# A change to a kernel

A Trainium2 kernel in raw Bass. Each change is traced through the code before it is run; then its result is given, and at the end why.

## The inputs

From the reference program:

~~~python
kernel_name = 'mk_early_fusion_d1_tok_img1024_r4_b84700'
~~~

The reference program's inputs, by name, type and shape:

~~~text
x: float32 [32, 3, 96, 96]
txt: float32 [32, 32, 256]
L0_tok_W: float32 [256, 768]
L0_tok_b: float32 [256]
L0_tok_class_token: float32 [1, 1, 256]
L0_tok_pos_embedding: float32 [1, 37, 256]
L0_attn_wq_lat: float32 [256, 64]
L0_attn_wk_lat: float32 [256, 64]
L0_attn_wv_lat: float32 [256, 64]
L0_attn_wq_heads: float32 [64, 256]
L0_attn_wk_heads: float32 [64, 256]
L0_attn_wv_heads: float32 [64, 256]
L0_attn_w_proj: float32 [256, 256]
L0_attn_b_proj: float32 [256]
L0_ffn_ln_g: float32 [256]
L0_ffn_ln_b: float32 [256]
L0_ffn_bn_g: float32 [256]
L0_ffn_bn_b: float32 [256]
L0_ffn_bn_mean: float32 [256]
L0_ffn_bn_var: float32 [256]
L0_ffn_Wr: float32 [256, 8]
L0_ffn_br: float32 [8]
L0_ffn_W_down: float32 [8, 256, 64]
L0_ffn_b_down: float32 [8, 64]
L0_ffn_W_up: float32 [8, 64, 256]
L0_ffn_b_up: float32 [8, 256]
~~~

## The kernel

This version passes the check below. Parts that the changes do not touch are left out, as marked.

~~~python
from contextlib import ExitStack
import numpy as np
import concourse.bass as bass
from concourse import mybir
ALU = mybir.AluOpType
ACT = mybir.ActivationFunctionType
F32 = mybir.dt.float32
BF16 = mybir.dt.bfloat16
I32 = mybir.dt.int32
U32 = mybir.dt.uint32
AX_X = mybir.AxisListType.X
ds = bass.ds
P = 128
B = 32
NPATCH, NTXT = 36, 32
T = 1 + NPATCH + NTXT
TP = T + 1
C = 256
KC = C // P
KX = 3 * 16 * 16 // P
RT = 4
NPT, NTT = NPATCH // RT, NTXT // RT
# ... lines 23 to 52 stand in the diff
        h0c = sb("h0c", [B, C])
        xT = sb("xT", [P, KC, B * TP])
# ... lines 55 to 61 stand in the diff
        wlqv = sb("wlqv", [P, KC, P])
        wlk = sb("wlk", [P, KC, P])
        whq = sb("whq", [LAT, C])
        whk = sb("whk", [LAT, C])
        whv = sb("whv", [P, C])
        latqv = sb("latqv", [P, GN])
        latk = sb("latk", [P, GN])
        wp = sb("wp", [P, KC, C])
        bp = sb("bp", [P, C])
        tokb = sb("tokb", [P, C])
# ... lines 72 to 81 left out
        wsel = sb("wsel", [P, G, WPK])
        hid = sb("hid", [HID + 1, G, T])
        xh = sb("xh", [P, 3, 2, C])
        xhc = sb("xhc", [B, C])
        st = sb("st", [P, 3, 2, 6])
        mv = sb("mv", [P, 3, 2, 2])
        sd = sb("sd", [P, 3, 2])
        rs = sb("rs", [P, 3, 2])
        ytile = sb("ytile", [P, 2, KC, P])
        h1 = sb("h1", [P, 2, C])
        zh = sb("zh", [P, 2, C])
        area = sb("area", [P, KX * C + 3 * KX * P + NPT * C])
# ... lines 94 to 107 stand in the diff
        ntop = sb("ntop", [B, 1])
        ex = sb("ex", [B, EXPERTS])
        exs = sb("exs", [B, 1])
        exr = sb("exr", [B, 1])
        pr = sb("pr", [B, EXPERTS])
        ptop = sb("ptop", [B, 8])
        pidx = sb("pidx", [B, 8], U32)
        gate_col = sb("gate_col", [B, P])
        idx_col = sb("idx_col", [B, 1])
        gate = sb("gate", [P, B])
        idx = sb("idx", [1, B], I32)
# ... lines 119 to 128 stand in the diff
        cls_dve, cls_sqrt, cls_x, bn_dve = sem("cls_dve"), sem("cls_sqrt"), sem("cls_x"), sem("bn_dve")
# ... lines 130 to 145 stand in the diff
            def load_patch(j, t):
                sp.dma_start(xin[:, t, :, :], patches[j, :, :, :]).then_inc(l_x[t], 16)
            load_patch(0, 0)
            sp.dma_start(wt[:, KX // 2:KX, :], wtok[:, KX // 2:KX, :]).then_inc(l_wt, 16)
            load_patch(1, 1)
            load_patch(2, 2)
            sp.dma_start(tokb[:, :], tok_b).then_inc(l_tokb, 16)
            sp.dma_start(posb, pos_rows).then_inc(l_pos, 16)
            for j in range(3, NPT):
                sp.wait_ge(patch_mm, j - 2)
                load_patch(j, j % 3)
            sp.dma_start(wall[:, :, :], experts).then_inc(l_wall, 16)
            with sp.Fori(0, NG) as i:
                sp.wait_ge(out_done, i * G + G)
                sp.dma_start(out[ds(i, 1), :, :].rearrange("o p n -> (o p) n"),
                             oT[:, ds(i, 1), :, :].rearrange("p o k n -> p (o k n)")).then_inc(stored, 16)
            sp.wait_ge(stored, 16 * NG)
        @block.gpsimd
        def _(pool):
            pool.memset(ident[:, :], 0.0).then_inc(consts, 1)
            pool.memset(ident_bf[:, :], 0.0).then_inc(consts, 1)
            pool.memset(head_of_row[:, :], 1.0).then_inc(consts, 1)
            pool.memset(seq_of_row[:, :], 1.0).then_inc(consts, 1)
# ... lines 169 to 175 stand in the diff
                pool.affine_select(out=m[:, :], in_=m[:, :], compare_op=ALU.is_ge, fill=0.0, base=0,
                                   pattern=[[-per, cnt]], channel_multiplier=1).then_inc(consts, 1)
                pool.wait_ge(consts, IDENTITIES + 1 + 2 * n)
                pool.affine_select(out=m[:, :], in_=m[:, :], compare_op=ALU.is_ge, fill=0.0, base=per - 1,
                                   pattern=[[per, cnt]], channel_multiplier=-1).then_inc(consts, 1)
            pad = xT[:, :, :].rearrange("p k (b t) -> p k b t", t=TP)[:, :, :, T:TP]
            pool.memset(pad, 0.0).then_inc(consts, 1)
            pool.wait_ge(l_pos, 16)
# ... lines 184 to 218 stand in the diff
                                 y4[:, :, :, ds(1 + j * RT, RT)]).then_inc(ytile_cp, 1)
            pool.wait_ge(yT_cp, B)
            gather_ytile(0, 0)
            gather_ytile(1, 1)
            with pool.Fori(1, NT // 2) as i:
                for t in range(2):
                    pool.wait_ge(proj_mm, i * 2 + t)
                    gather_ytile(i * 2 + t, t)
            pool.wait_ge(proj_mm, NT)
            gather_ytile(NT - 1, 0)
            pool.wait_ge(l_wall, 16)
            pool.wait_ge(r_dve, 11)
            def pick(b, t):
                e = pool.value_load(idx[0:1, ds(b, 1)], min_val=0, max_val=EXPERTS - 1)
                pool.tensor_copy(wsel[:, t:t + 1, :], wall[:, ds(e, 1), :]).then_inc(wsel_cp, 1)
            for t in range(G):
                pick(t, t)
            with pool.Fori(1, NG) as i:
                for t in range(G):
                    pool.wait_ge(up_mm, i * G + t - G + 1)
                    pick(i * G + t, t)
        @block.scalar
        def _(act):
            act.dma_start(wt[:, 0:KX // 2, :], wtok[:, 0:KX // 2, :]).then_inc(l_wt, 16)
            act.dma_start(h0c[:, :], cls_tok).then_inc(l_cls, 16)
            act.dma_start(xhc[:, :], pos_cls).then_inc(l_cls, 16)
            act.dma_start(colp[:, :, :], cols).then_inc(l_cols, 16)
# ... lines 246 to 252 stand in the diff
            act.dma_start(whk[:, :], w_heads_k).then_inc(l_wattn, 16)
            act.dma_start(whv[LAT:P, :], w_heads_v).then_inc(l_wattn, 16)
            act.dma_start(wp[:, :, :], w_proj).then_inc(l_wproj, 16)
            act.dma_start(bp[:, :], b_proj).then_inc(l_wproj, 16)
            x4 = xT[:, :, :].rearrange("p k (b t) -> p k b t", t=TP)
            act.wait_ge(consts, FILLED)
            act.wait_ge(bn_dve, 1)
            act.activation(bn_tmp[:, :], bn_scale[:, :], ACT.Sqrt).then_inc(cls_sqrt, 1)
            act.wait_ge(cls_dve, 3)
            act.activation(sd[0:B, 0, 0:1], mv[0:B, 0, 0, 1:2], ACT.Sqrt, bias=eps_col[0:B, :]).then_inc(cls_sqrt, 1)
            act.wait_ge(xpose_a, 1)
            act.copy(x4[:, :, :, 0:1].rearrange("p k b o -> p k (b o)"),
                     ps[:, 6, 0:KC * B].rearrange("p (k b) -> p k b", k=KC)).then_inc(xT_done, 1)
            def evac_tiles(j, t, with_txt=True):
                act.wait_ge(xpose_a, j + 2)
                for u, at in ((0, 1), (1, 1 + NPATCH)):
                    if u and not with_txt:
                        continue
                    last = act.copy(
                        x4[:, :, :, j * RT + at:(j + 1) * RT + at],
# ... lines 273 to 278 left out
            for j in range(NPT):
                deviations(j, j % 3)
                if j:
                    evac_tiles(j - 1, (j - 1) % 3)
            evac_tiles(NPT - 1, (NPT - 1) % 3, with_txt=False)
            def latqv_out(g, first=False):
                act.wait_ge(latqv_mm, g + 1)
                if not first:
                    act.wait_ge(q_mm, g)
# ... lines 288 to 328 stand in the diff
            r4 = h1T[:, :, :].rearrange("p k (b t) -> p k b t", t=TP)
            def deviation_c(n, s, rows):
                act.wait_ge(aggr_c, n + 1)
                act.activation(sd[0:rows, s, 0:1], mv[0:rows, s, 0, 1:2], ACT.Sqrt, bias=eps2_col[0:rows, :],
                               scale=1.0 + EPS).then_inc(sqrt_c, 1)
            def evac_c(n, s, at, cnt):
                act.wait_ge(xpose_c, n + 1)
                for k in range(KC):
                    act.activation(z4[:, k, :, ds(at, cnt)],
# ... lines 338 to 340 left out
                src = ps[:, 6 + s, 0:KC * B * cnt].rearrange("p (k b s) -> p k b s", k=KC, s=cnt)
                if cnt == 1:
                    act.copy(r4[:, :, :, 0], src[:, :, :, 0]).then_inc(h1T_cp, 1)
                else:
                    act.copy(r4[:, :, :, ds(at, cnt)], src).then_inc(h1T_cp, 1)
# ... lines 346 to 348 left out
            with act.Fori(0, (NT - 3) // 2) as i:
# ... lines 350 to 357 left out
            act.activation(ex[:, :], lg[:, :], ACT.Exp, bias=ntop[:, :], accum_out=exs[:, :]).then_inc(r_act, 1)
            act.wait_ge(hid_ones, 1)
            def relu(b, t, first=False):
                act.wait_ge(down_mm, b + 1)
                if not first:
                    act.wait_ge(up_mm, b - G + 1)
                act.activation(hid[0:HID, t, :], ps[0:HID, t % 2, 0:T], ACT.Relu,
                               bias=wsel[0:HID, t, WPK - 1:WPK]).then_inc(relu_done, 1)
            for t in range(G):
                relu(t, t, first=True)
            with act.Fori(1, NG) as i:
                for t in range(G):
                    relu(i * G + t, t)
        @block.tensor
        def _(pe):
            pe.wait_ge(consts, IDENTITIES)
            pe.wait_ge(cls_x, 1)
            for k in range(KC):
                last = nc.tensor.transpose(ps[:, 6, k * B:(k + 1) * B], xhc[:, k * P:(k + 1) * P],
                                           ident[0:B, 0:B])
            last.then_inc(xpose_a, 1)
            def products(j, t, turn, first=False):
# ... lines 380 to 382 left out
                for k in range(KX):
                    last = nc.tensor.matmul(ps[:, t, 0:C], xin[:, t, k, :], wt[:, k, :], start=(k == 0),
                                            stop=(k == KX - 1))
                last.then_inc(patch_mm, 1)
            def transposes(j, t, first=False, with_txt=True):
# ... lines 388 to 390 left out
                for u in range(2 if with_txt else 1):
                    for k in range(KC):
                        c = (2 * u + k) * P
                        last = nc.tensor.transpose(ps[:, 3 + t, c:c + P], xh[:, t, u, k * P:(k + 1) * P],
                                                   ident[:, :])
                last.then_inc(xpose_a, 1)
            pe.wait_ge(l_wt, 32)
            for j in range(NPT):
# ... lines 399 to 401 left out
            transposes(NPT - 1, (NPT - 1) % 3, with_txt=False)
            def latents(g, first=False):
                cols_ = ds(g * GN, GN)
# ... lines 405 to 416 left out
            def heads(g, first=False):
                pe.wait_ge(latqv_cp, g + 1)
                for u in range(2):
                    if not first:
                        pe.wait_ge((v_cpd, v_cpa)[u], g)
                    for w in range(2):
                        s = 2 * u + w
                        last = nc.tensor.matmul(ps[0:TP, 6 + u, w * C:(w + 1) * C],
                                                latqv[LAT:P, s * TP:(s + 1) * TP], whv[LAT:P, :],
                                                start=True, stop=True)
                    last.then_inc(v_mm, 1)
                if not first:
                    pe.wait_ge(q_cp, g)
# ... lines 430 to 434 left out
                if not first:
                    pe.wait_ge(k_cp, g)
                for k in range(KC):
                    last = nc.tensor.matmul(ps[:, 4 + k, 0:GN], whk[:, k * P:(k + 1) * P], latk[0:LAT, :],
                                            start=True, stop=True)
                last.then_inc(k_mm, 1)
            pe.wait_ge(l_wattn, 16 * 5)
            pe.wait_ge(xT_done, NPT + 1)
            pe.wait_ge(consts, PADDING)
            latents(0, first=True)
            latents(1)
            heads(0, first=True)
            with pe.Fori(1, NG - 1) as i:
# ... lines 448 to 524 stand in the diff
                if not cls:
                    pe.wait_ge(ytile_cp, n)
                for k in range(KC):
                    lhsT = y4[:, k, :, 0] if cls else ytile[:, 1 - s, k, :]
                    last = nc.tensor.matmul(ps[0:rows, s, 0:C], lhsT, wp[:, k, :], start=(k == 0),
                                            stop=(k == KC - 1))
                last.then_inc(proj_mm, 1)
            def ln2_out(n, s, cls=False, end=False):
                rows = B if cls else P
                pe.wait_ge(zh_done, n + 1)
                for k in range(KC):
                    nc.tensor.transpose(ps[:, 2 + s, k * rows:(k + 1) * rows], zh[0:rows, s, k * P:(k + 1) * P],
                                        ident[0:rows, 0:rows])
                for k in range(KC):
                    nc.tensor.transpose(ps[:, 6 + s, k * rows:(k + 1) * rows], h1[0:rows, s, k * P:(k + 1) * P],
                                        ident[0:rows, 0:rows])
                for k in range(KC):
                    last = nc.tensor.matmul(ps[:, 4 + k, 0:B], zh[0:rows, s, k * P:(k + 1) * P],
                                            ident[0:B, 0:B] if cls else seq_of_row[:, :], start=cls, stop=end,
                                            skip_group_check=True)
                last.then_inc(xpose_c, 1)
            pe.wait_ge(yT_cp, B)
            pe.wait_ge(l_wproj, 32)
# ... lines 548 to 558 left out
            with pe.Fori(1, (NT - 3) // 2) as i:
# ... lines 560 to 564 left out
            ln2_out(NT, NT % 2, end=True)
# ... lines 566 to 571 left out
            nc.tensor.matmul(ps[:, 4, 0:B], gate_col[:, :], ident[0:B, 0:B], start=True, stop=True)
            nc.tensor.matmul(ps[0:1, 5, 0:B], idx_col[:, :], ident[0:B, 0:B], start=True, stop=True)\
                .then_inc(r_bcast, 1)
            def down(b, t):
                for k in range(KC):
                    last = nc.tensor.matmul(ps[0:HID, t % 2, 0:T], wsel[:, t, k * HID:(k + 1) * HID],
                                            zT[:, k, ds(b * TP, T)], start=(k == 0), stop=(k == KC - 1))
# ... lines 579 to 585 left out
            def ffn_step(b, t, first=False, end=False):
                if not end:
# ... lines 588 to 592 left out
                if not end:
                    down(b + 2, (t + 2) % G)
# ... lines 595 to 598 left out
            for b in range(G):
                ffn_step(b, b, first=(b < 2))
            with pe.Fori(1, NG - 1) as i:
                for t in range(G):
                    ffn_step(i * G + t, t)
            for b in range(B - G, B):
                ffn_step(b, b % G, end=(b + 2 >= B))
        @block.vector
        def _(dve):
            nc.vector.memset(hid[HID:HID + 1, :, :], 1.0).then_inc(hid_ones, 1)
            dve.wait_ge(l_cols, 48)
            nc.vector.tensor_scalar(bn_scale[:, :], colp[:, 5, :], EPS, None, ALU.add).then_inc(bn_dve, 1)
            dve.wait_ge(cls_sqrt, 1)
            nc.vector.reciprocal(bn_scale[:, :], bn_tmp[:, :]).then_inc(bn_dve, 1)
            dve.wait_ge(bn_dve, 2)
            nc.vector.tensor_tensor(bn_scale[:, :], bn_scale[:, :], colp[:, 2, :], ALU.mult).then_inc(bn_dve, 1)
            nc.vector.tensor_tensor(zs_shift[:, :], colp[:, 1, :], colp[:, 4, :], ALU.subtract).then_inc(bn_dve, 1)
            dve.wait_ge(bn_dve, 4)
            nc.vector.scalar_tensor_tensor(zs_scale[:, :], bn_scale[:, :], 1.0 / T, colp[:, 0, :], ALU.mult,
                                           ALU.mult).then_inc(bn_dve, 1)
            nc.vector.tensor_tensor(bn_tmp[:, :], zs_shift[:, :], bn_scale[:, :], ALU.mult).then_inc(bn_dve, 1)
# ... lines 620 to 628 left out
            nc.vector.reciprocal(rs[0:B, 0, 0:1], sd[0:B, 0, 0:1]).then_inc(cls_dve, 1)
            dve.wait_ge(cls_dve, 4)
            nc.vector.tensor_scalar(xhc[:, :], h0c[:, :], mv[0:B, 0, 0, 0:1], rs[0:B, 0, 0:1], ALU.subtract,
                                    ALU.mult).then_inc(cls_x, 1)
            def ln1(j, t, first=False, with_txt=True):
                nu = 2 if with_txt else 1
                if with_txt:
                    nc.vector.bn_stats(st[:, t, 1, :], h0[:, j + NPT, :])
                dve.wait_ge(patch_mm, j + 1)
                nc.vector.tensor_tensor(h0[:, j, :], ps[:, t, 0:C], posb[:, j, :], ALU.add).then_inc(h_added, 1)
# ... lines 639 to 645 left out
                nc.vector.reciprocal(rs[:, t, 0:nu], sd[:, t, 0:nu]).then_inc(recip_a, 1)
# ... lines 647 to 649 left out
                for u in range(nu):
                    last = nc.vector.tensor_scalar(xh[:, t, u, :], h0[:, j + u * NPT, :], mv[:, t, u, 0:1], rs[:, t, u:u + 1],
                                                   ALU.subtract, ALU.mult)
                last.then_inc(norm_a, 1)
            dve.wait_ge(cls_x, 1)
            dve.wait_ge(l_txt, 16)
            dve.wait_ge(posb_done, 1)
            for j in range(NPT):
                ln1(j, j % 3, first=(j < 3), with_txt=(j < NTT))
            def latk_out(g, first=False):
                dve.wait_ge(latk_mm, g + 1)
                if not first:
                    dve.wait_ge(k_mm, g)
# ... lines 663 to 719 stand in the diff
                dve.wait_ge(proj_mm, n + 1)
                nc.vector.tensor_tensor(h1[0:rows, s, :], ps[0:rows, s, 0:C], old, ALU.add).then_inc(h1_done, 1)
            def take_stats(n, s, rows=P):
                dve.wait_ge(h1_done, n + 1)
                nc.vector.bn_stats(st[0:rows, s, 0, :], h1[0:rows, s, :]).then_inc(stats_c, 1)
            def merge_stats(s, rows=P):
                nc.vector.bn_aggr(mv[0:rows, s, 0, :], st[0:rows, s, 0, :]).then_inc(aggr_c, 1)
            def invert(n, s, rows=P):
                dve.wait_ge(sqrt_c, n + 1)
                nc.vector.reciprocal(rs[0:rows, s, 0:1], sd[0:rows, s, 0:1]).then_inc(recip_c, 1)
            def standardise(n, s, rows=P):
                dve.wait_ge(recip_c, n + 1)
                nc.vector.tensor_scalar(zh[0:rows, s, :], h1[0:rows, s, :], mv[0:rows, s, 0, 0:1],
                                        rs[0:rows, s, 0:1], ALU.subtract, ALU.mult).then_inc(zh_done, 1)
# ... lines 734 to 746 left out
            with dve.Fori(0, (NT - 3) // 2) as i:
# ... lines 748 to 757 left out
            for k in range(KC):
                last = nc.vector.tensor_scalar(zbn[:, k, :], ps[:, 4 + k, 0:B], zs_scale[:, k:k + 1],
                                               zs_shift[:, k:k + 1], ALU.mult, ALU.add)
# ... lines 761 to 766 left out
            nc.vector.tensor_scalar(ntop[:, :], top[:, 0:1], -1.0, None, ALU.mult).then_inc(r_dve, 1)
            dve.wait_ge(r_act, 1)
            nc.vector.reciprocal(exr[:, :], exs[:, :]).then_inc(r_dve, 1)
            dve.wait_ge(r_dve, 5)
            nc.vector.tensor_scalar(pr[:, :], ex[:, :], exr[:, 0:1], None, ALU.mult).then_inc(r_dve, 1)
# ... lines 772 to 777 left out
            nc.vector.tensor_copy(gate_col[:, :], ptop[:, 0:1].to_broadcast([B, P])).then_inc(r_dve, 1)
# ... lines 779 to 781 left out
            def finish(b, g, t):
                dve.wait_ge(up_mm, b + 1)
                nc.vector.scalar_tensor_tensor(
                    oT[:, ds(g, 1), :, t * T:(t + 1) * T].rearrange("p o k n -> p (o k) n"),
                    ps[:, 2 + t % 2, 0:KC * T].rearrange("p (k n) -> p k n", k=KC), gate[:, ds(b, 1)],
                    h1T[:, :, ds(b * TP, T)], ALU.mult, ALU.add).then_inc(out_done, 1)
            dve.wait_ge(h1T_cp, NT + 1)
            dve.wait_ge(r_dve, 12)
            with dve.Fori(0, NG) as i:
                for t in range(G):
                    finish(i * G + t, i, t)
_OUT = (NG, P, KC * G * T)
def kernel(**inputs):
    import concourse.bacc as bacc
    from concourse.bass_utils import run_bass_kernel_spmd as run
    a = {k: np.asarray(v) for k, v in inputs.items()}
    con = np.ascontiguousarray
    x = a["x"].reshape(B, 3, 6, 16, 6, 16).transpose(0, 2, 4, 1, 3, 5).reshape(B, NPT, RT, KX, P)
    patches = x.transpose(1, 4, 3, 0, 2).reshape(NPT, P, KX, P)
    tiled = lambda w: w.reshape(-1, P, w.shape[-1]).transpose(1, 0, 2)
    pos = a["L0_tok_pos_embedding"][0]
    pos_rows = np.broadcast_to(pos[1:1 + NPATCH].reshape(NPT, RT, C).transpose(1, 0, 2), (B, RT, NPT, C))
    rows = lambda r, n: np.broadcast_to(r.reshape(1, -1), (n, r.size))
    col = lambda r: r.reshape(KC, P).T
    up_ = np.zeros((EXPERTS, P, C), np.float32)
    up_[:, 0:HID] = a["L0_ffn_W_up"]
    up_[:, HID] = a["L0_ffn_b_up"]
# ... lines 809 to 818 stand in the diff
        pos_rows=pos_rows.reshape(P, NPT, C), tok_b=rows(a["L0_tok_b"], P),
        cls_tok=rows(a["L0_tok_class_token"], B), pos_cls=rows(pos[0], B),
        w_lat_qv=tiled(np.concatenate([a["L0_attn_wq_lat"], a["L0_attn_wv_lat"]], 1)),
        w_lat_k=tiled(np.concatenate([a["L0_attn_wk_lat"]] * 2, 1)), w_heads_q=a["L0_attn_wq_heads"], w_heads_k=a["L0_attn_wk_heads"],
# ... lines 823 to 830 stand in the diff
    out = nc.dram_tensor("out_rows", _OUT, F32, kind="ExternalOutput").ap()
    early_fusion(nc, *args, out)
    r = run(nc, [arrays], core_ids=[0])
    got = np.asarray(r.results[0]["out_rows"])
    got = got.reshape(NG, P, KC, G, T).transpose(0, 3, 4, 2, 1)
    return con(got.reshape(B, T, C))
~~~

## The check

Each version is built for the chip and then run in the instruction-level simulator with its race detector on. The run must end, and the outputs must be finite and agree with the reference within bounds. A version can fail by a data race, a semaphore race, a deadlock, NaN or inf, wrong values, a read of memory that it has not written, or a refusal by the build. The simulator fills memory that was never written with NaN and refuses most reads of bytes that still belong to an earlier tile.

## Change 1, to the kernel above

~~~diff
--- before.py
+++ after.py
@@ -23,30 +23,26 @@
 NT = NPT + NTT
 HEADS, HD, LAT = 16, 16, 64
 HH = P // HD
-QB, NQ = 14, TP // 14
-ROWS = HH * QB
+HQ = 4
+HC = HQ * TP
+VS = P // HQ
 G = 4
 GN = G * TP
 NG = B // G
 EXPERTS, HID = 8, 64
-VW = HD + 1
 EPS = 1e-5
 NEG = -1e30
 WPK = KC * HID + C + 1
-def width(i):
-    return QB * (i + 1)
-def offset(i):
-    return QB * i * (i + 1)
 def early_fusion(nc, patches, wtok, txt, pos_rows, tok_b, cls_tok, pos_cls, w_lat_qv, w_lat_k, w_heads_q,
-                 w_heads_k, w_heads_v, w_proj, b_proj, cols, w_router, b_router, experts, causal, out):
+                 w_heads_k, w_heads_v, w_proj, b_proj, cols, w_router, b_router, experts, out):
     with ExitStack() as ctx:
         def sb(name, shape, dt=F32):
             return ctx.enter_context(nc.sbuf_tensor(name, shape, dt))
         def sem(name):
             return ctx.enter_context(nc.semaphore(name))
         ident = sb("ident", [P, P])
-        ident_bf = sb("ident_bf", [ROWS, ROWS], BF16)
-        mask = sb("mask", [ROWS, offset(NQ)], BF16)
+        ident_bf = sb("ident_bf", [TP, TP], BF16)
+        mask = sb("mask", [TP, HQ, TP], BF16)
         head_of_row = sb("head_of_row", [P, HH])
         seq_of_row = sb("seq_of_row", [P, B])
         h0 = sb("h0", [P, NT, C])
@@ -55,7 +51,7 @@
         qT = sb("qT", [P, KC, B * TP])
         kT = sb("kT", [P, KC, B * TP])
         yT = sb("yT", [P, KC, B * TP])
-        v = sb("v", [TP, B, HEADS, VW])
+        v = sb("v", [TP, B, C])
         zT, h1T = xT, qT
         oT = kT[:, :, :].rearrange("p k n -> p (k n)")[:, 0:NG * KC * G * T]\
             .rearrange("p (g k n) -> p g k n", g=NG, k=KC)
@@ -94,14 +90,23 @@
         wt = area[:, 0:KX * C].rearrange("p (k n) -> p k n", k=KX)
         xin = area[:, KX * C:KX * C + 3 * KX * P].rearrange("p (s k n) -> p s k n", s=3, k=KX)
         posb = area[:, KX * C + 3 * KX * P:].rearrange("p (j n) -> p j n", j=NPT)
-        n_q, n_d, n_p = 2 * HEADS * TP, 2 * 2 * NQ * TP, 2 * HEADS * TP
-        qblk = area[:, 0:n_q].rearrange("p (s f i h q) -> p s f i h q", s=2, f=2, i=NQ, h=HH)
-        dif = area[0:ROWS, n_q:n_q + n_d].rearrange("p (s f i n) -> p s f i n", s=2, f=2, i=NQ)
-        prob = area[0:TP, n_q + n_d:n_q + n_d + n_p].rearrange("p (s h n) -> p s h n", s=2, h=HEADS)
-        maskf = h1[0:ROWS, :, :].rearrange("p s n -> p (s n)")[:, 0:offset(NQ)]
-        mx = sb("mx", [ROWS, 2, NQ, 2])
-        rc = sb("rc", [TP, 2, HEADS])
-        yn = sb("yn", [TP, 2, C])
+        at = 0
+        def piece(rows, dims):
+            nonlocal at
+            n = int(np.prod(dims))
+            flat = area[0:rows, at:at + n]
+            at += n
+            names = " ".join("abcd"[:len(dims)])
+            return flat.rearrange(f"p ({names}) -> p {names}", **dict(zip("abcd", dims)))
+        kblk = piece(P, (KC, 2, HQ, TP))
+        dif = piece(TP, (KC, 2, HQ, TP))
+        prob = piece(TP, (KC, 2, HQ, TP))
+        qs = piece(P, (2, KC, TP))
+        vs = piece(TP, (2, HEADS, VS))
+        yraw = piece(P, (KC, 2, TP))
+        mx = sb("mx", [TP, KC, 2, HQ])
+        rc = sb("rc", [TP, HEADS])
+        yn = sb("yn", [TP, C])
         zbn = sb("zbn", [P, KC, B])
         lg = sb("lg", [B, EXPERTS])
         top = sb("top", [B, 8])
@@ -119,10 +124,9 @@
         ps = ctx.enter_context(nc.psum_tensor("ps", [P, 8, 512], F32))
         l_wt, l_txt, l_pos, l_tokb, l_cls = (sem(n) for n in ("l_wt", "l_txt", "l_pos", "l_tokb", "l_cls"))
         l_x = [sem(f"l_x{t}") for t in range(3)]
-        l_wattn, l_wproj, l_cols, l_wall, l_mask = (sem(n) for n in
-                                                    ("l_wattn", "l_wproj", "l_cols", "l_wall", "l_mask"))
+        l_wattn, l_wproj, l_cols, l_wall = (sem(n) for n in ("l_wattn", "l_wproj", "l_cols", "l_wall"))
         consts, posb_done, bproj_done = sem("consts"), sem("posb_done"), sem("bproj_done")
-        mask_done, dif_init, hid_ones = sem("mask_done"), sem("dif_init"), sem("hid_ones")
+        mask_done, vs_ones, hid_ones = sem("mask_done"), sem("vs_ones"), sem("hid_ones")
         patch_mm, h_added, stats_a, aggr_a, sqrt_a, recip_a, norm_a, xpose_a, xT_done = (
             sem(n) for n in ("patch_mm", "h_added", "stats_a", "aggr_a", "sqrt_a", "recip_a", "norm_a",
                              "xpose_a", "xT_done"))
@@ -130,16 +134,18 @@
         latqv_mm, latk_mm, latqv_cp, latk_cp, v_mm, q_mm, k_mm, q_cp, k_cp, v_cpa, v_cpd = (
             sem(n) for n in ("latqv_mm", "latk_mm", "latqv_cp", "latk_cp", "v_mm", "q_mm", "k_mm", "q_cp",
                              "k_cp", "v_cpa", "v_cpd"))
-        qblk_done, score_mm, max_done, sub_done, prob_xp, exp_done, pv_mm, rec_done, ynorm, yT_xp, yT_cp = (
-            sem(n) for n in ("qblk_done", "score_mm", "max_done", "sub_done", "prob_xp", "exp_done", "pv_mm",
-                             "rec_done", "ynorm", "yT_xp", "yT_cp"))
+        qs_done, kblk_done, vs_done, score_mm, max_done, sub_done, prob_xp, exp_done = (
+            sem(n) for n in ("qs_done", "kblk_done", "vs_done", "score_mm", "max_done", "sub_done",
+                             "prob_xp", "exp_done"))
+        pv_mm, yraw_cp, yraw_xp, rec_done, ynorm, yT_xp, yT_cp = (
+            sem(n) for n in ("pv_mm", "yraw_cp", "yraw_xp", "rec_done", "ynorm", "yT_xp", "yT_cp"))
         ytile_cp, proj_mm, h1_done, stats_c, aggr_c, sqrt_c, recip_c, zh_done, xpose_c, zT_cp, h1T_cp = (
             sem(n) for n in ("ytile_cp", "proj_mm", "h1_done", "stats_c", "aggr_c", "sqrt_c", "recip_c",
                              "zh_done", "xpose_c", "zT_cp", "h1T_cp"))
         r_dve, r_act, r_logit, r_bcast = sem("r_dve"), sem("r_act"), sem("r_logit"), sem("r_bcast")
         wsel_cp, down_mm, relu_done, up_mm, out_done, stored = (
             sem(n) for n in ("wsel_cp", "down_mm", "relu_done", "up_mm", "out_done", "stored"))
-        FILLED, IDENTITIES, PADDING, V_ONES = 6, 8, 13, 14
+        FILLED, IDENTITIES, PADDING = 6, 8, 13
         block = ctx.enter_context(nc.Block())
         @block.sync
         def _(sp):
@@ -169,7 +175,7 @@
             pool.memset(eps_col[:, :], EPS).then_inc(consts, 1)
             pool.memset(eps2_col[:, :], EPS * EPS).then_inc(consts, 1)
             pool.wait_ge(consts, FILLED)
-            for m, n in ((ident, P), (ident_bf, ROWS)):
+            for m, n in ((ident, P), (ident_bf, TP)):
                 pool.affine_select(out=m[:, :], in_=m[:, :], compare_op=ALU.not_equal, fill=1.0, base=0,
                                    pattern=[[-1, n]], channel_multiplier=1).then_inc(consts, 1)
             for n, (m, per, cnt) in enumerate(((head_of_row, HD, HH), (seq_of_row, RT, B))):
@@ -184,35 +190,57 @@
             pool.wait_ge(l_tokb, 16)
             pool.tensor_tensor(posb, posb, tokb[:, :].unsqueeze(1).to_broadcast([P, NPT, C]), ALU.add)\
                 .then_inc(posb_done, 1)
-            pool.memset(v[:, :, :, :], 1.0).then_inc(consts, 1)
-            pool.wait_ge(l_mask, 16)
-            pool.tensor_copy(mask[:, :], maskf).then_inc(mask_done, 1)
+            pool.memset(mask[:, :, :], 0.0).then_inc(mask_done, 1)
+            pool.wait_ge(mask_done, 1)
+            pool.affine_select(out=mask[:, :, :], in_=mask[:, :, :], compare_op=ALU.is_ge, fill=NEG, base=0,
+                               pattern=[[0, HQ], [-1, TP]], channel_multiplier=1).then_inc(mask_done, 1)
             pool.wait_ge(norm_a, NPT)
             pool.wait_ge(cls_x, 1)
             pool.wait_ge(l_wproj, 16 * 2)
-            pool.memset(dif, NEG).then_inc(dif_init, 1)
+            pool.memset(vs, 1.0).then_inc(vs_ones, 1)
             pool.tensor_tensor(h0[:, :, :], h0[:, :, :], bp[:, :].unsqueeze(1).to_broadcast([P, NT, C]),
                                ALU.add).then_inc(bproj_done, 1)
             pool.tensor_tensor(h0c[:, :], h0c[:, :], bp[0:B, :], ALU.add).then_inc(bproj_done, 1)
-            def build_qblk(b, t, first=False):
-                if not first:
-                    pool.wait_ge(score_mm, b - 1)
-                for f in range(2):
-                    last = pool.tensor_tensor(
-                        qblk[:, t, f, :, :, :],
-                        qT[:, f, ds(b * TP, TP)].rearrange("p (i q) -> p i q", q=QB).unsqueeze(2)
-                        .to_broadcast([P, NQ, HH, QB]),
-                        head_of_row[:, :].unsqueeze(1).unsqueeze(3).to_broadcast([P, NQ, HH, QB]), ALU.mult)
-                last.then_inc(qblk_done, 1)
+            def take_queries(b, t, first=False):
+                if not first:
+                    pool.wait_ge(score_mm, b * 2 - 2)
+                pool.tensor_copy(qs[:, t, :, :], qT[:, :, ds(b * TP, TP)]).then_inc(qs_done, 1)
+            def build_kblk(b, f, first=False):
+                if not first:
+                    pool.wait_ge(score_mm, b * 2 + f - 1)
+                pool.tensor_tensor(
+                    kblk[:, f, :, :, :].rearrange("p c h k -> p (c h) k"),
+                    kT[:, f, ds(b * TP, TP)].unsqueeze(1).to_broadcast([P, HH, TP]),
+                    head_of_row[:, :].unsqueeze(2).to_broadcast([P, HH, TP]), ALU.mult).then_inc(kblk_done, 1)
+            def take_values(b, t, first=False):
+                if not first:
+                    pool.wait_ge(pv_mm, b * 2 - 2)
+                pool.tensor_copy(vs[:, t, :, 0:HD],
+                                 v[:, ds(b, 1), :].rearrange("p o (h d) -> p (o h) d", d=HD))\
+                    .then_inc(vs_done, 1)
             pool.wait_ge(patch_mm, NPT)
-            pool.wait_ge(consts, V_ONES)
             pool.wait_ge(q_cp, 1)
-            build_qblk(0, 0, first=True)
-            build_qblk(1, 1, first=True)
+            pool.wait_ge(k_cp, 1)
+            take_queries(0, 0, first=True)
+            take_queries(1, 1, first=True)
+            build_kblk(0, 0, first=True)
+            build_kblk(0, 1, first=True)
             pool.wait_ge(q_cp, NG)
+            pool.wait_ge(k_cp, NG)
+            pool.wait_ge(v_cpa, NG)
+            pool.wait_ge(v_cpd, NG)
+            pool.wait_ge(vs_ones, 1)
+            take_values(0, 0, first=True)
+            build_kblk(1, 0)
+            build_kblk(1, 1)
+            take_values(1, 1, first=True)
             with pool.Fori(1, B // 2) as i:
                 for t in range(2):
-                    build_qblk(i * 2 + t, t)
+                    b = i * 2 + t
+                    take_queries(b, t)
+                    build_kblk(b, 0)
+                    build_kblk(b, 1)
+                    take_values(b, t)
             y4 = yT[:, :, :].rearrange("p k (b t) -> p k b t", t=TP)
             def gather_ytile(j, slot):
                 pool.tensor_copy(ytile[:, slot, :, :].rearrange("p k (b s) -> p k b s", s=RT),
@@ -246,7 +274,6 @@
             act.dma_start(wr[:, :, :], w_router).then_inc(l_cols, 16)
             act.dma_start(br[:, :], b_router).then_inc(l_cols, 16)
             act.dma_start(h0[:, NPT:NT, :], txt).then_inc(l_txt, 16)
-            act.dma_start(maskf, causal).then_inc(l_mask, 16)
             act.dma_start(wlqv[:, :, :], w_lat_qv).then_inc(l_wattn, 16)
             act.dma_start(wlk[:, :, :], w_lat_k).then_inc(l_wattn, 16)
             act.dma_start(whq[:, :], w_heads_q).then_inc(l_wattn, 16)
@@ -288,41 +315,57 @@
                 act.copy(latqv[:, :], ps[:, 0, 0:GN]).then_inc(latqv_cp, 1)
             def qv_out(g):
                 act.wait_ge(v_mm, g * 2 + 2)
-                act.copy(v[:, ds(g * G + 2, 2), :, 0:HD],
-                         ps[0:TP, 7, :].rearrange("p (b h d) -> p b h d", b=2, h=HEADS)).then_inc(v_cpa, 1)
+                act.copy(v[:, ds(g * G + 2, 2), :],
+                         ps[0:TP, 7, :].rearrange("p (b n) -> p b n", b=2)).then_inc(v_cpa, 1)
                 act.wait_ge(q_mm, g + 1)
                 act.activation(qT[:, :, ds(g * GN, GN)], ps[:, 2:4, 0:GN], ACT.Copy,
                                scale=float(HD) ** -0.5).then_inc(q_cp, 1)
-            act.wait_ge(consts, V_ONES)
             latqv_out(0, first=True)
             with act.Fori(0, NG - 1) as i:
                 act.wait_ge(v_mm, i * 2 + 2)
-                act.copy(v[:, ds(i * G + 2, 2), :, 0:HD],
-                         ps[0:TP, 7, :].rearrange("p (b h d) -> p b h d", b=2, h=HEADS)).then_inc(v_cpa, 1)
+                act.copy(v[:, ds(i * G + 2, 2), :],
+                         ps[0:TP, 7, :].rearrange("p (b n) -> p b n", b=2)).then_inc(v_cpa, 1)
                 latqv_out(i + 1)
                 act.wait_ge(q_mm, i + 1)
                 act.activation(qT[:, :, ds(i * GN, GN)], ps[:, 2:4, 0:GN], ACT.Copy,
                                scale=float(HD) ** -0.5).then_inc(q_cp, 1)
             qv_out(NG - 1)
+            def exps(b, f, first=False):
+                n = b * 2 + f
+                if not first:
+                    act.wait_ge(pv_mm, n - 1)
+                for c in range(2):
+                    act.wait_ge(prob_xp, n * 2 + c + 1)
+                    act.activation(prob[:, f, c, :, :].rearrange("p h n -> p (h n)"), ps[0:TP, 4 + c, 0:HC],
+                                   ACT.Exp).then_inc(exp_done, 1)
+            def yraw_out(b, f, first=False):
+                n = b * 2 + f
+                act.wait_ge(pv_mm, n + 1)
+                if not first:
+                    act.wait_ge(yraw_xp, n - 1)
+                act.copy(yraw[:, f, :, :].rearrange("p c n -> p (c n)"),
+                         ps[:, 6, f * 2 * TP:(f + 1) * 2 * TP]).then_inc(yraw_cp, 1)
             def yT_out(b):
                 act.wait_ge(yT_xp, b + 1)
-                act.copy(yT[:, :, ds(b * TP, TP)], ps[:, 7, 0:KC * TP].rearrange("p (k n) -> p k n", k=KC))\
-                    .then_inc(yT_cp, 1)
-            def exps(b, t, first=False):
-                if not first:
-                    act.wait_ge(pv_mm, b - 1)
-                for k in range(3):
-                    act.wait_ge(prob_xp, b * 3 + k + 1)
-                    ni = min(2, NQ - 2 * k)
-                    src = ps[0:TP, 2 + k, 0:ni * 2 * ROWS].rearrange("p (i h q) -> p i h q", i=ni, q=QB)
-                    dst = prob[:, t, :, 2 * k * QB:(2 * k + ni) * QB].rearrange("p h (i q) -> p i h q", q=QB)
-                    act.activation(dst, src, ACT.Exp).then_inc(exp_done, 1)
+                act.copy(yT[:, :, ds(b * TP, TP)],
+                         ps[:, 6, HC:HC + KC * TP].rearrange("p (k n) -> p k n", k=KC)).then_inc(yT_cp, 1)
+            act.wait_ge(patch_mm, NPT)
             exps(0, 0, first=True)
-            exps(1, 1, first=True)
+            exps(0, 1, first=True)
+            yraw_out(0, 0, first=True)
+            exps(1, 0)
+            yraw_out(0, 1, first=True)
+            exps(1, 1)
+            yraw_out(1, 0)
             with act.Fori(1, B // 2) as i:
                 for t in range(2):
-                    yT_out(i * 2 + t - 2)
-                    exps(i * 2 + t, t)
+                    b = i * 2 + t
+                    exps(b, 0)
+                    yraw_out(b - 1, 1)
+                    yT_out(b - 2)
+                    exps(b, 1)
+                    yraw_out(b, 0)
+            yraw_out(B - 1, 1)
             yT_out(B - 2)
             yT_out(B - 1)
             z4 = zT[:, :, :].rearrange("p k (b t) -> p k b t", t=TP)
@@ -448,77 +491,97 @@
                 latents(i + 1)
                 heads(i)
             heads(NG - 1)
-            def scores(b, t, first=False):
-                pe.wait_ge(qblk_done, b + 1)
-                if not first:
-                    pe.wait_ge(sub_done, b - 1)
-                bank = ps[0:ROWS, t, :]
-                nc.tensor.matmul(bank[:, 0:offset(NQ)], ident_bf[:, :], mask[:, :], start=True, stop=False,
-                                 skip_group_check=True)
-                for i in range(NQ):
-                    for f in range(2):
-                        c, w = offset(i) + f * width(i), width(i)
-                        last = nc.tensor.matmul(bank[:, c:c + w], qblk[:, t, f, i, :, :].rearrange("p h q -> p (h q)"),
-                                                kT[:, f, ds(b * TP, w)], start=False,
-                                                stop=(i == NQ - 1 and f == 1), skip_group_check=True)
+            def scores(b, f, t, first=False):
+                n = b * 2 + f
+                if f == 0:
+                    pe.wait_ge(qs_done, b + 1)
+                pe.wait_ge(kblk_done, n + 1)
+                if not first:
+                    pe.wait_ge(sub_done, n - 1)
+                for c in range(2):
+                    bank = ps[0:TP, 2 * f + c, 0:HC]
+                    nc.tensor.matmul(bank, ident_bf[:, :], mask[:, :, :].rearrange("p h k -> p (h k)"),
+                                     start=True, stop=False)
+                    last = nc.tensor.matmul(bank, qs[:, t, f, :],
+                                            kblk[:, f, c, :, :].rearrange("p h k -> p (h k)"), start=False,
+                                            stop=True)
                 last.then_inc(score_mm, 1)
-            def prob_transposes(b, t, first=False):
-                pe.wait_ge(sub_done, b + 1)
-                for k in range(3):
+            def prob_transposes(b, f, first=False):
+                n = b * 2 + f
+                pe.wait_ge(sub_done, n + 1)
+                for c in range(2):
                     if not first:
-                        pe.wait_ge(exp_done, b * 3 - 2 + k)
-                    for n, i in enumerate(range(2 * k, min(2 * k + 2, NQ))):
-                        for f in range(2):
-                            c = (2 * n + f) * ROWS
-                            last = nc.tensor.transpose(ps[0:TP, 2 + k, c:c + ROWS], dif[:, t, f, i, :],
-                                                       ident[0:ROWS, 0:ROWS])
+                        pe.wait_ge(exp_done, n * 2 - 1 + c)
+                    for h in range(HQ):
+                        last = nc.tensor.transpose(ps[0:TP, 4 + c, h * TP:(h + 1) * TP], dif[:, f, c, h, :],
+                                                   ident[0:TP, 0:TP])
                     last.then_inc(prob_xp, 1)
-            def weighted_values(b, t, first=False):
-                pe.wait_ge(exp_done, b * 3 + 3)
-                if not first:
-                    pe.wait_ge(ynorm, b - 1)
-                for h in range(HEADS):
-                    last = nc.tensor.matmul(ps[0:TP, 5 + t, h * VW:(h + 1) * VW], prob[:, t, h, :],
-                                            v[:, ds(b, 1), h, :].rearrange("p o d -> p (o d)"),
-                                            start=True, stop=True)
+            def weighted_values(b, f, t, first=False):
+                n = b * 2 + f
+                pe.wait_ge(exp_done, n * 2 + 2)
+                if f == 0:
+                    pe.wait_ge(vs_done, b + 1)
+                if not first:
+                    pe.wait_ge(yraw_cp, n - 1)
+                for c in range(2):
+                    for h in range(HQ):
+                        last = nc.tensor.matmul(ps[h * VS:(h + 1) * VS, 6, (2 * f + c) * TP:(2 * f + c + 1) * TP],
+                                                vs[:, t, f * HH + c * HQ + h, :], prob[:, f, c, h, :],
+                                                start=True, stop=True, tile_position=(0, h * VS),
+                                                skip_group_check=True)
                 last.then_inc(pv_mm, 1)
-            def y_transposes(b, t, first=False):
+            def yraw_transposes(b, f, first=False):
+                n = b * 2 + f
+                pe.wait_ge(yraw_cp, n + 1)
+                if not first:
+                    pe.wait_ge(ynorm, b)
+                for c in range(2):
+                    at = (2 * f + c) * P
+                    last = nc.tensor.transpose(ps[0:TP, 7, at:at + P], yraw[:, f, c, :], ident[:, :])
+                last.then_inc(yraw_xp, 1)
+            def y_transposes(b, first=False):
                 pe.wait_ge(ynorm, b + 1)
                 if not first:
                     pe.wait_ge(yT_cp, b)
                 for k in range(KC):
-                    last = nc.tensor.transpose(ps[:, 7, k * TP:(k + 1) * TP], yn[:, t, k * P:(k + 1) * P],
-                                               ident[0:TP, 0:TP])
+                    last = nc.tensor.transpose(ps[:, 6, HC + k * TP:HC + (k + 1) * TP],
+                                               yn[:, k * P:(k + 1) * P], ident[0:TP, 0:TP])
                 last.then_inc(yT_xp, 1)
-            pe.wait_ge(mask_done, 1)
+            def attend(b, t, end=False):
+                early = b if isinstance(b, int) else 4
+                scores(b, 1, t, first=(early == 0))
+                prob_transposes(b, 0, first=(early == 0))
+                if early > 0:
+                    weighted_values(b - 1, 1, 1 - t, first=(early == 1))
+                    yraw_transposes(b - 1, 0, first=(early == 1))
+                if early > 1:
+                    y_transposes(b - 2, first=(early == 2))
+                if not end:
+                    scores(b + 1, 0, 1 - t)
+                prob_transposes(b, 1)
+                weighted_values(b, 0, t, first=(early == 0))
+                if early > 0:
+                    yraw_transposes(b - 1, 1, first=(early == 1))
+            pe.wait_ge(mask_done, 2)
             pe.wait_ge(latqv_cp, NG)
             pe.wait_ge(latk_cp, NG)
+            scores(0, 0, 0, first=True)
+            pe.wait_ge(q_cp, NG)
             pe.wait_ge(k_cp, NG)
-            scores(0, 0, first=True)
-            scores(1, 1, first=True)
-            pe.wait_ge(q_cp, NG)
             pe.wait_ge(v_cpa, NG)
             pe.wait_ge(v_cpd, NG)
-            prob_transposes(0, 0, first=True)
-            scores(2, 0)
-            prob_transposes(1, 1)
-            weighted_values(0, 0, first=True)
-            def attend(b, t, end=False):
-                if not end:
-                    scores(b + 1, 1 - t)
-                y_transposes(b - 2, t, first=isinstance(b, int) and b == 2)
-                prob_transposes(b, t)
-                weighted_values(b - 1, 1 - t, first=isinstance(b, int) and b == 2)
-            for b in range(2, 4):
+            for b in range(4):
                 attend(b, b % 2)
             with pe.Fori(2, B // 2 - 1) as i:
                 for t in range(2):
                     attend(i * 2 + t, t)
             for b in range(B - 2, B):
                 attend(b, b % 2, end=(b + 1 == B))
-            y_transposes(B - 2, 0)
-            weighted_values(B - 1, 1)
-            y_transposes(B - 1, 1)
+            weighted_values(B - 1, 1, 1)
+            yraw_transposes(B - 1, 0)
+            y_transposes(B - 2)
+            yraw_transposes(B - 1, 1)
+            y_transposes(B - 1)
             y4 = yT[:, :, :].rearrange("p k (b t) -> p k b t", t=TP)
             def project(n, s, cls=False):
                 rows = B if cls else P
@@ -663,57 +726,51 @@
                 nc.vector.tensor_copy(latk[0:LAT, :], ps[0:LAT, 1, 0:GN]).then_inc(latk_cp, 1)
             def kv_out(g):
                 dve.wait_ge(v_mm, g * 2 + 1)
-                nc.vector.tensor_copy(v[:, ds(g * G, 2), :, 0:HD],
-                                      ps[0:TP, 6, :].rearrange("p (b h d) -> p b h d", b=2, h=HEADS))\
+                nc.vector.tensor_copy(v[:, ds(g * G, 2), :],
+                                      ps[0:TP, 6, :].rearrange("p (b n) -> p b n", b=2))\
                     .then_inc(v_cpd, 1)
                 dve.wait_ge(k_mm, g + 1)
                 nc.vector.tensor_copy(kT[:, :, ds(g * GN, GN)], ps[:, 4:6, 0:GN]).then_inc(k_cp, 1)
-            dve.wait_ge(consts, V_ONES)
             latk_out(0, first=True)
             with dve.Fori(0, NG - 1) as i:
                 kv_out(i)
                 latk_out(i + 1)
             kv_out(NG - 1)
-            def shift(b, t, first=False):
-                dve.wait_ge(score_mm, b + 1)
-                def block(i):
-                    return ps[0:ROWS, t, offset(i):offset(i + 1)].rearrange("p (f w) -> p f w", f=2)
-                for i in range(NQ):
-                    last = nc.vector.tensor_reduce(mx[:, t, i, :], block(i), AX_X, ALU.max)
-                last.then_inc(max_done, 1)
-                dve.wait_ge(max_done, b + 1)
-                if not first:
-                    dve.wait_ge(prob_xp, b * 3 - 3)
-                for i in range(NQ):
-                    w = width(i)
-                    last = nc.vector.tensor_tensor(dif[:, t, :, i, 0:w], block(i),
-                                                   mx[:, t, i, :].unsqueeze(2).to_broadcast([ROWS, 2, w]),
-                                                   ALU.subtract)
-                last.then_inc(sub_done, 1)
-            def normalise(b, t, first=False):
-                dve.wait_ge(pv_mm, b + 1)
-                o = ps[0:TP, 5 + t, 0:HEADS * VW].rearrange("p (h d) -> p h d", d=VW)
-                nc.vector.reciprocal(rc[:, t, :], o[:, :, HD]).then_inc(rec_done, 1)
+            def shift(b, f, first=False):
+                n = b * 2 + f
+                scores_ = ps[0:TP, 2 * f:2 * f + 2, 0:HC].rearrange("p c (h k) -> p c h k", k=TP)
+                dve.wait_ge(score_mm, n + 1)
+                nc.vector.tensor_reduce(mx[:, f, :, :], scores_, AX_X, ALU.max).then_inc(max_done, 1)
+                dve.wait_ge(max_done, n + 1)
+                if not first:
+                    dve.wait_ge(prob_xp, n * 2 - 2)
+                nc.vector.tensor_tensor(dif[:, f, :, :, :], scores_,
+                                        mx[:, f, :, :].unsqueeze(3).to_broadcast([TP, 2, HQ, TP]),
+                                        ALU.subtract).then_inc(sub_done, 1)
+            def normalise(b, first=False):
+                o = ps[0:TP, 7, :].rearrange("p (h d) -> p h d", d=VS)
+                dve.wait_ge(yraw_xp, b * 2 + 2)
+                nc.vector.reciprocal(rc[:, :], o[:, :, HD]).then_inc(rec_done, 1)
                 dve.wait_ge(rec_done, b + 1)
                 if not first:
-                    dve.wait_ge(yT_xp, b - 1)
-                nc.vector.tensor_tensor(yn[:, t, :].rearrange("p (h d) -> p h d", d=HD), o[:, :, 0:HD],
-                                        rc[:, t, :].unsqueeze(2).to_broadcast([TP, HEADS, HD]), ALU.mult)\
+                    dve.wait_ge(yT_xp, b)
+                nc.vector.tensor_tensor(yn[:, :].rearrange("p (h d) -> p h d", d=HD), o[:, :, 0:HD],
+                                        rc[:, :].unsqueeze(2).to_broadcast([TP, HEADS, HD]), ALU.mult)\
                     .then_inc(ynorm, 1)
-            dve.wait_ge(dif_init, 1)
-            shift(0, 0, first=True)
-            shift(1, 1, first=True)
-            shift(2, 0)
-            normalise(0, 0, first=True)
-            shift(3, 1)
-            normalise(1, 1, first=True)
-            with dve.Fori(1, B // 2 - 1) as i:
+            dve.wait_ge(patch_mm, NPT)
+            for b in range(4):
+                shift(b, 0, first=(b == 0))
+                if b > 1:
+                    normalise(b - 2, first=(b == 2))
+                shift(b, 1, first=(b == 0))
+            with dve.Fori(2, B // 2) as i:
                 for t in range(2):
                     b = i * 2 + t
-                    shift(b + 2, t)
-                    normalise(b, t)
-            normalise(B - 2, 0)
-            normalise(B - 1, 1)
+                    shift(b, 0)
+                    normalise(b - 2)
+                    shift(b, 1)
+            normalise(B - 2)
+            normalise(B - 1)
             def add_residual(n, s, j, cls=False):
                 rows = B if cls else P
                 old = h0c[:, :] if cls else h0[:, ds(j, 1), :].rearrange("p o n -> p (o n)")
@@ -809,10 +866,6 @@
     bd = np.zeros((EXPERTS, P, 1), np.float32)
     bd[:, 0:HID, 0] = a["L0_ffn_b_down"]
     down_ = a["L0_ffn_W_down"].reshape(EXPERTS, KC, P, HID).transpose(0, 2, 1, 3).reshape(EXPERTS, P, KC * HID)
-    causal = np.zeros((HH, QB, offset(NQ)), np.float32)
-    for i in range(NQ):
-        late = np.arange(width(i))[None, :] > i * QB + np.arange(QB)[:, None]
-        causal[:, :, offset(i):offset(i + 1)] = np.tile(np.where(late, np.float32(NEG), np.float32(0)), (1, 2))
     arrays = dict(
         patches=patches, wtok=tiled(a["L0_tok_W"].T),
         txt=a["txt"].reshape(B, NTT, RT, C).transpose(0, 2, 1, 3).reshape(P, NTT, C),
@@ -823,8 +876,7 @@
         w_heads_v=a["L0_attn_wv_heads"], w_proj=tiled(a["L0_attn_w_proj"]), b_proj=rows(a["L0_attn_b_proj"], P),
         cols=np.stack([col(a["L0_ffn_" + n]) for n in ("ln_g", "ln_b", "bn_g", "bn_b", "bn_mean", "bn_var")], 1),
         w_router=tiled(a["L0_ffn_Wr"]), b_router=rows(a["L0_ffn_br"], B),
-        experts=np.concatenate([down_, up_, bd], 2).transpose(1, 0, 2),
-        causal=causal.reshape(ROWS, offset(NQ)))
+        experts=np.concatenate([down_, up_, bd], 2).transpose(1, 0, 2))
     nc = bacc.Bacc("TRN2", target_bir_lowering=False, num_devices=1)
     arrays = {f"in_{k}": con(v) for k, v in arrays.items()}
     args = [nc.dram_tensor(k, v.shape, F32, kind="ExternalInput").ap() for k, v in arrays.items()]
~~~

### Trace

1. Hunks in order.
   - Constants: `HQ=4`, `HC=280`, `VS=32` replace `QB`, `NQ`, `ROWS`, `VW`; `causal` is dropped; `ident_bf` is [70,70] and `mask` [70,4,70] bf16.
   - `v` becomes [TP,B,C].
   - `area` is recut into `kblk`, `dif`, `prob`, `qs`, `vs`, `yraw`; `mx`, `rc`, `yn` shrink.
   - Semaphores: `l_mask`, `dif_init`, `qblk_done` and the count `V_ONES` go; `vs_ones`, `qs_done`, `kblk_done`, `vs_done`, `yraw_cp`, `yraw_xp` come.
   - Pool builds the mask, `kblk`, `qs`, `vs`.
   - Scalar: `exps` on banks 4, 5; `yraw_out` and `yT_out` on bank 6.
   - Tensor: scores in banks 0-3, transposes in 4-5, weighted values and y transposes in 6, yraw transposes in 7.
   - Vector: `shift` over two banks, `normalise` on bank 7.
   - Host: the causal array goes.

2. Space. `area` is 6·256 + 3·6·128 + 9·256 = 6144 words per partition. The pieces are kblk 0-1120, dif to 2240, prob to 3360, qs to 3640, vs to 4664, yraw to 4944. They fit, and the other changed tensors shrink. Semaphores come out three fewer and six more, small against the 256 on the core, of which some are reserved.

3. Aliases of `area`. wt holds 0-1536, xin to 3840, posb to 6144. Pool's `memset(vs, 1.0)` lands on xin and posb after `pool.wait_ge(norm_a, NPT)`. The ninth norm follows the ninth posb add, which waited for `patch_mm` 9. `kblk` and `qs` follow `pool.wait_ge(patch_mm, NPT)`, `dif` follows the vector engine's and `prob` the scalar engine's new wait of the same count. `yraw` lies in posb; its write follows `pv_mm`, hence `vs_done`, hence that Pool wait. Ordered.

4. Does any wait depend on removed increments? `consts` now ends at 13 = `PADDING`, and the three `V_ONES` waits go too. `mask_done` gets 1 from the memset and 2 from the select, and PE waits for 2. `vs_ones` is waited for before `take_values(0, 0)`. Nothing is stranded.

5. Values. `affine_select` keeps where q − k ≥ 0 and fills NEG elsewhere: causal. Scores are qs [128,70] against kblk [128,280], giving [q,(h,k)], one full bank group per mask/score pair. `dif` is transposed to [k,q] and exponentiated; vs [70 keys,32] against it gives 16 value rows and 16 rows of sums. Head f·8+c·4+h lands at column (2f+c)·128+h·32 of bank 7, matching `o[:, :, HD]` with d=32. `yn` returns to head·16+d. Correct.

6. Operands. The vector reads are [70,2,4,70], three free dims and one PSUM input. `tile_position=(0, h * VS)` is 0, 32, 64, 96 and agrees with output partitions h·32, which the Trainium skill's TensorE page requires. All 128 rows of bank 6 columns 0-280 are written before `yraw_out` reads them. Outputs are fp32 and Pool never touches PSUM.

7. Deadlock, first trips. Pool issues two `qs` and two `kblk` before its NG waits, so `scores(0,0)` can run. attend(0): `scores(0,1)` needs kblk_done 2; `scores(1,0)` needs qs_done 2, kblk_done 3 and sub_done 1, and `build_kblk(1,0)` waits for score_mm 1, met. `prob_transposes(0,1)` waits for exp_done 1 and 2, from `exps(0,0)`. attend(1): transposes (1,0) need exp_done 3, 4; `weighted_values(0,1)` needs 4; `scores(2,0)` needs kblk_done 5, whose build waits for score_mm 3. attend(2): `yraw_transposes(1,0)` needs yraw_cp 3 and ynorm 1; `normalise(0)` needs yraw_xp 2, made in attend(1). Scalar runs exps(2,0), yraw_out(1,1), yT_out(0), exps(2,1), each fed before PE stalls. Tail: `normalise(30)` needs yraw_xp 62 from attend(31) and yT_xp 30; the last calls then run in turn. No cycle.

8. SBUF reuse. `build_kblk(b,f)` waits for 2b+f−1, exactly the score two steps back. `take_queries` at 2b−2 and `take_values` at 2b−2 cover (b−2,1). `prob[f]` reuse waits for pv_mm n−1, `dif[f]` for prob_xp 2n−2, `yraw[f]` for yraw_xp n−1, `yn` for yT_xp b. All exact.

9. PSUM banks other than 6. Banks 2f, 2f+1: `sub_done` n−1 covers the previous subtraction. Banks 4, 5: exp_done 2n−1+c covers the previous exp. Bank 7: `ynorm` b covers the previous normalise, and `normalise` waits for both halves. Each has one owner at a time.

10. Bank 6 holds weighted values at 0-140 (f=0) and 140-280 (f=1), and y transposes at 280-420. Are PE writes ordered against scalar reads of the other columns? Take `weighted_values(2,1)`, n=5: it waits for exp_done 12 (`exps(2,1)`) and yraw_cp 4 (through `yraw_out(1,1)`). The reader `yraw_out(2,0)` is the fifth yraw_cp and comes after `exps(2,1)` on the scalar queue, waiting only for pv_mm 5. PE between these points waits for kblk_done, sub_done, exp_done up to 12, ynorm 1 and yraw_cp 4; none implies yraw_cp 5. The write of columns 140-280 and the read of 0-140 are therefore unordered.

11. Second pair: PE issues `weighted_values(b-1, 1)`, `yraw_transposes(b-1, 0)`, `y_transposes(b-2)`. Scalar runs `yraw_out(b-1, 1)` as soon as pv_mm 2b arrives. `y_transposes(b-2)` waits for ynorm b−1 and yT_cp b−2, neither of which needs `yraw_out(b-1, 1)`. Only two short transposes separate pv_mm from this write, so real overlap is plausible. Likewise `weighted_values(b,0)` waits for yraw_cp 2b−1, and `yT_out(b-2)` comes later on the scalar queue.

12. Do disjoint columns excuse this? The PSUM page of the Trainium skill says that two engines on one bank and quadrant at once collide even at disjoint columns, and that guarding must be by bank × quadrant. Both sides touch all four quadrants, so only the column split separates them. No byte is shared, so a purely byte-based detector would stay silent.

13. Weighing: values, deadlock, space and SBUF order close. The open fault is bank 6, shared between PE writes and scalar reads with only column-wise waits, from the first batches on. The forecast is a PSUM bank conflict reported as a data race; the doubt is whether the detector judges by bank or by byte.

Verdict before the run: it fails with a data race (chance of passing: 40 in 100).

### Result

The version failed with a data race.

~~~text
PsumBankConflict: PSUM bank conflict (core 0): PE WRITE(ps) and the earlier Activation READ(ps) both use PSUM bank 6, partitions 0-31, and nothing orders them: the earlier instruction is Activation instruction #72 and engine PE is only synchronized with Activation instructions through #71.
Prior Instruction I-556 : ACT TensorCopy wait:S[pv_mm]>=1 out=[dt.float32@area_set+4664:[[6144, 128], [1, 140]]] in=[dt.float32@ps_set+3072:[[4096, 128], [1, 140]]]  update:S[yraw_cp]++1
Current Instruction I-1091 :  PE Matmult wait:S[exp_done]>=4 out=[dt.float32@ps_set+3212:[[4096, 32], [1, 70]]] in=[dt.float32@area_set+2800:[[6144, 70], [1, 70]], dt.float32@area_set+3896:[[6144, 70], [1, 32]]] start_tensor_calc=True stop_tensor_calc=True tile_size=(128, 32) tile_position=(0, 0) 
  Fil
~~~

## Trying a fix

Steps 10 and 11: I-556 is `yraw_out(0, 0)` reading bank 6 from 3072; I-1091 is `weighted_values(0, 1)` writing 3212, whose `first=(early == 1)` drops even the n−1 wait. Every bank 6 write must await the preceding scalar read; the cut tail adds nothing needed.

~~~diff
--- before.py
+++ after.py
@@ -523,5 +523,5 @@
                     pe.wait_ge(vs_done, b + 1)
                 if not first:
-                    pe.wait_ge(yraw_cp, n - 1)
+                    pe.wait_ge(yraw_cp, n)
                 for c in range(2):
                     for h in range(HQ):
@@ -553,11 +553,14 @@
                 prob_transposes(b, 0, first=(early == 0))
                 if early > 0:
-                    weighted_values(b - 1, 1, 1 - t, first=(early == 1))
+                    weighted_values(b - 1, 1, 1 - t)
                     yraw_transposes(b - 1, 0, first=(early == 1))
                 if early > 1:
+                    pe.wait_ge(yraw_cp, b * 2)
                     y_transposes(b - 2, first=(early == 2))
                 if not end:
                     scores(b + 1, 0, 1 - t)
                 prob_transposes(b, 1)
+                if early > 1:
+                    pe.wait_ge(yT_cp, b - 1)
                 weighted_values(b, 0, t, first=(early == 0))
                 if early > 0:
@@ -580,4 +583,5 @@
             weighted_values(B - 1, 1, 1)
             yraw_transposes(B - 1, 0)
+            pe.wait_ge(yraw_cp, 2 * B)
             y_transposes(B - 2)
             yraw_transposes(B - 1, 1)
~~~

Bank 6 now alternates: weighted values, `yraw_out`, y transposes, `yT_out`, each write behind the last read. The new risk is deadlock. Each awaited read needs only products already issued: `yraw_out(b-1, 1)` needs `pv_mm` 2b and `yraw_xp` 2b−2, and `yT_out(b-2)` needs `yT_xp` b−1. The tail reaches 2B, and `y_transposes(B - 1)` already waits for `yT_cp` B−1. A second fault in an unexecuted stretch remains possible, but the other banks' counts close. Chance of passing: 86 in 100.

The patched version passed the check.

The run passed, with no bank conflict left and no deadlock from the added waits. The patched version was not run on a chip. The patch cures the fault: each later PE write to bank 6 now follows the scalar read before it. It gives up the overlap of those writes with reads of other columns in that bank. The `yraw_cp`, `yT_cp` and tail waits ran together, so none is proven alone. The printed lines show no further place to mend.

## Why change 1 failed

The rule comes from the PSUM page of the Trainium skill: accesses from two engines to one bank and quadrant need an order even at disjoint columns.

Before the change the vector engine alone read the value banks 5 and 6, and PE waited for `ynorm`. The y transposes had bank 7, guarded by `yT_cp`.

A chip would be exposed too: the page reports `PSUM_COLLISION` and mostly wrong data for readers whose accesses overlap. Whether this pair overlaps in time there is not run.

The trace in hindsight. The forecast before the first run was right. Step 10 decided it, with step 12 supplying the rule by bank and quadrant. Step 10 traced n=5; the pair reported is the first trip, n=1. The wait that `first` skipped there was for `yraw_cp` 0, which holds nothing back, so dropping `first` orders the pair only together with the raised count `n`.

Step 12's doubt, "a purely byte-based detector would stay silent", is settled: the checker judges by bank and partitions. Step 11's further pairs are ordered in the patched version: `y_transposes(b - 2)` there follows a wait for `yraw_cp` 2b, and `weighted_values(b, 0)` one for `yT_cp` b−1. The one message reported neither of them.

Step 10 has a slip that leaves its conclusion standing: `yraw_out(2, 0)` does not wait only for `pv_mm` 5, because it also waits for `yraw_xp` 3. PE reaches that count in `yraw_transposes(1, 0)`, before `weighted_values(2, 0)`, so the wait adds no order against `weighted_values(2, 1)`.

To carry over. When a change packs several products into one PSUM bank, check every two accesses by different engines to the same bank and quadrant, reads and writes alike, not just those that share columns, and check the `first` calls that skip a wait.
